# LoRA kernel: rank-16 products in plain fp32 instead of a two-part float32r split, with new A staging, B gather and Bx copies

A Trainium2 kernel in raw Bass, reviewed for correctness before it was run.

## The reference

~~~python
import numpy as np
import jax
import jax.numpy as jnp
def _softmax(x, axis=-1):
    return jax.nn.softmax(x, axis=axis)
def _gelu(x):
    return jax.nn.gelu(x, approximate=True)
def _silu(x):
    return jax.nn.silu(x)
def _sigmoid(x):
    return jax.nn.sigmoid(x)
def _layernorm(x, axis=-1, eps=1e-05):
    m = jnp.mean(x, axis=axis, keepdims=True)
    v = jnp.var(x, axis=axis, keepdims=True)
    return (x - m) / jnp.sqrt(v + eps)
def _scatter_add(tgt, idx, src, axis=0):
    return tgt.at[idx].add(src)
def _segment_sum(src, seg, n):
    return jax.ops.segment_sum(src, seg, n)
kernel_name = 'mk_cond_resid_d1_seqx_r4_3d6235'
def setup_inputs(seed: int=0):
    np.random.seed(seed)
    _w = jnp.asarray
    def _rec_inputs():
        import jax
        import jax.numpy as jnp
        _rk = jax.random.key(seed)
        x = -0.000125 + 0.9999 * jax.random.normal(jax.random.fold_in(_rk, 1), (64, 64, 1024), jnp.float32)
        _lenS = 64 - jax.random.randint(jax.random.fold_in(_rk, 7), (64,), 0, max(1, 64 // 4) + 1, jnp.int32)
        _lenS2 = 64 - jax.random.randint(jax.random.fold_in(_rk, 8), (64,), 0, max(1, 64 // 4) + 1, jnp.int32)
        itok_B_3_7 = jax.random.randint(jax.random.fold_in(_rk, 11), (64,), 3, 8, jnp.int32)
        return (x, itok_B_3_7)
    x, itok_B_3_7 = _rec_inputs()
    def _L0_cond_setup():
        import jax, jax.numpy as jnp
        import numpy as np
        RANK = 16
        ALPHA = 16.0
        SCALING = ALPHA / RANK
        N_ADAPTERS = 8
        IN_F = 1024
        OUT_F = 1024
        BATCH = 4
        SEQ = 512
        key = jax.random.key(seed)
        kx, ka, kb, ki = jax.random.split(key, 4)
        x = jax.random.normal(kx, (BATCH, SEQ, IN_F), dtype=jnp.float32)
        A = jax.random.normal(ka, (N_ADAPTERS, OUT_F, RANK), dtype=jnp.float32) * 0.02
        B = jax.random.normal(kb, (N_ADAPTERS, RANK, IN_F), dtype=jnp.float32) * 0.02
        adapter_ids = jax.random.randint(ki, (BATCH,), 0, N_ADAPTERS, dtype=jnp.int32)
        return {'x': x, 'A': A, 'B': B, 'adapter_ids': adapter_ids}
    _L0_cond_all = _L0_cond_setup()
    _L0_cond_in = {k: v for k, v in _L0_cond_all.items() if k in ('A', 'B')}
    del _L0_cond_all
    return {'x': x, 'itok_B_3_7': itok_B_3_7, 'L0_cond_A': _L0_cond_in['A'], 'L0_cond_B': _L0_cond_in['B']}
def reference(x, itok_B_3_7, L0_cond_A, L0_cond_B):
    import jax
    import jax.numpy as jnp
    def _L0_cond_ref(x, A, B, adapter_ids):
        import jax, jax.numpy as jnp
        import numpy as np
        RANK = 16
        ALPHA = 16.0
        SCALING = ALPHA / RANK
        N_ADAPTERS = 8
        IN_F = 1024
        OUT_F = 1024
        BATCH = 4
        SEQ = 512
        B_sel = B[adapter_ids]
        A_sel = A[adapter_ids]
        Bx = jnp.einsum('bni,bri->bnr', x, B_sel)
        out = jnp.einsum('bnr,bor->bno', Bx, A_sel)
        return out * SCALING
    x = x + _L0_cond_ref(x, L0_cond_A, L0_cond_B, itok_B_3_7)
    return x
_drawn_inputs = setup_inputs
def setup_inputs(seed=0):
    import zlib
    import numpy as np
    out = dict(_drawn_inputs(seed))
    spreads = {}
    factors = {}
    for name, (base, spread) in spreads.items():
        noise = np.random.default_rng([zlib.crc32(name.encode()), seed]).standard_normal(out[name].shape)
        drawn = base * np.exp(spread * noise) if base else spread * noise
        out[name] = jnp.asarray(drawn.astype(out[name].dtype))
    for name, factor in factors.items():
        out[name] = (out[name] * factor).astype(out[name].dtype)
    return out
~~~

## The kernel before

This version passed the check below.

~~~python
from contextlib import ExitStack
import numpy as np
import concourse.bass as bass
from concourse import mybir
def lora_kernel(nc: bass.Bass, x: bass.AP, ids: bass.AP, a_in: bass.AP, b_in: bass.AP, out: bass.AP):
    F32, F32R, I32 = mybir.dt.float32, mybir.dt.float32r, mybir.dt.int32
    ALU = mybir.AluOpType
    SEQS, SEQ, D = x.shape
    ADAPTERS, RANK, _ = b_in.shape
    P = 128
    CHUNKS = D // P
    PER_TILE = P // SEQ
    DUO_SEQS = 2 * PER_TILE
    DUOS = SEQS // DUO_SEQS
    TILES = 2 * DUOS
    BANK = 512
    HALF = CHUNKS // 2
    HALVES = D // BANK
    J = BANK // P
    QUAD = 2 * RANK
    K_UP = 4 * RANK
    UNITS = 4
    B_UNITS = 2
    A_BANKS = 4
    A_BY_ACT = (5, 7)
    A_BY_DVE = (0, 1, 2, 3, 4, 6)
    B_HOME, A_HOME, PARTS_HOME = TILES - 1, TILES - 2, TILES - 6
    B_OWN = CHUNKS * RANK
    WARM_UPS = 21
    GROUP = ADAPTERS // 2
    PAIR = 2
    PAIRS = ADAPTERS // PAIR
    rows = x.rearrange("s t d -> (s t) d").rearrange("(n p) d -> p n d", p=P)
    out_rows = out.rearrange("s t d -> (s t) d").rearrange("(n p) d -> p n d", p=P)
    LOADS = [(0, 1), (1, 2)] + [(t, t + 2) for t in range(2, TILES, 2)]
    LOAD_OF = {tile: n for n, (first, end) in enumerate(LOADS) for tile in range(first, end)}
    ctx = ExitStack()
    with ctx:
        def sb(name, shape, dt=F32):
            return ctx.enter_context(nc.sbuf_tensor(name, shape, dt))
        def pb(name, shape):
            return ctx.enter_context(nc.psum_tensor(name, shape, F32))
        def sem(name):
            return ctx.enter_context(nc.semaphore(name))
        x_all = sb("x_all", [P, TILES, D])
        id_row = sb("id_row", [1, SEQS], I32)
        b_table = sb("b_table", [P, ADAPTERS * B_OWN])
        a_table = sb("a_table", [P, ADAPTERS * BANK], F32R)
        ident = sb("ident", [P, P])
        x_t = [sb(f"x_t{i}", [P, CHUNKS, 2, P]) for i in range(2)]
        b_duo = [sb(f"b_duo{i}", [P, DUO_SEQS, CHUNKS, QUAD]) for i in range(2)]
        bx_parts = [sb(f"bx_parts{i}", [P, DUO_SEQS, P], F32R) for i in range(2)]
        a_duo = [sb(f"a_duo{i}", [P, DUO_SEQS, BANK], F32R) for i in range(2)]
        b_nat = x_all[:, B_HOME, :]
        a_nat = x_all[:, A_HOME, :].rearrange("p (a o) -> p a o", a=ADAPTERS)
        a_parts = (x_all[:, PARTS_HOME:A_HOME, :].rearrange("p n d -> p (n d)")
                   .rearrange("p (a j k) -> p a j k", a=ADAPTERS, j=J))
        t_bank = [pb(f"t_bank{i}", [P, BANK]) for i in range(2)]
        bx_bank = [pb(f"bx_bank{i}", [P, BANK]) for i in range(2)]
        y_banks = [pb(f"y_banks{i}", [P, D]) for i in range(2)]
        ids_loaded = sem("ids_loaded")
        a_loaded = [sem(f"a_loaded{g}") for g in range(2)]
        b_loaded = sem("b_loaded")
        x_loaded = [sem(f"x_loaded{n}") for n in range(len(LOADS))]
        stored = sem("stored")
        ident_steps = sem("ident_steps")
        parts_zeroed = sem("parts_zeroed")
        a_high_done = sem("a_high_done")
        a_rest_done = sem("a_rest_done")
        t_filled = sem("t_filled")
        t_copied = sem("t_copied")
        a_filled = sem("a_filled")
        a_copied_act = sem("a_copied_act")
        a_copied_dve = sem("a_copied_dve")
        a_gathered = sem("a_gathered")
        b_gathered = sem("b_gathered")
        bx_done = sem("bx_done")
        high_done = sem("high_done")
        rest_done = sem("rest_done")
        parts_done = sem("parts_done")
        y_filled = sem("y_filled")
        y_drained = sem("y_drained")
        block = ctx.enter_context(nc.Block())
        def a_bank(a):
            half = a % A_BANKS // 2
            return y_banks[a % 2][:, half * BANK:(half + 1) * BANK]
        def a_raw(pair):
            raw = a_nat[:, pair * PAIR:(pair + 1) * PAIR, :].rearrange("p a (o r) -> p (a o) r", r=RANK)
            return raw.unsqueeze(2).to_broadcast([P, PAIR * J * HALVES, 2, RANK])
        def a_part(pair, part):
            both = (a_parts[:, pair * PAIR:(pair + 1) * PAIR, :, :]
                    .rearrange("p a j (h e t r) -> p (a j h) e t r", h=HALVES, e=2, t=2))
            return both[:, :, :, part, :]
        def a_row(a):
            return a_table[:, a * BANK:(a + 1) * BANK]
        def own_tokens(duo, first_row, end_row):
            blocks = (bx_parts[duo % 2][first_row:end_row, :, :]
                      .rearrange("k (t s) (b n) -> k t (s b) n", t=2, b=PER_TILE))
            return blocks[:, :, 0::PER_TILE + 1, :]
        @block.sync
        def _(sp):
            for g in range(2):
                of = slice(g * GROUP, (g + 1) * GROUP)
                sp.dma_start(a_nat[:, of, :],
                             a_in.rearrange("a (p o) r -> p a (o r)", p=P)[:, of, :]).then_inc(a_loaded[g], 16)
            for n, (first, end) in enumerate(LOADS):
                if end > PARTS_HOME:
                    sp.wait_ge(a_filled, ADAPTERS)
                sp.dma_start(x_all[:, first:end, :], rows[:, first:end, :]).then_inc(x_loaded[n], 16)
            for tile in range(TILES):
                sp.wait_ge(y_drained, tile + 1)
                sp.dma_start(out_rows[:, tile, :], x_all[:, tile, :]).then_inc(stored, 16)
            sp.wait_ge(stored, 16 * TILES)
        @block.gpsimd
        def _(pool):
            nc.gpsimd.memset(ident[:, :], 0.0).then_inc(ident_steps, 1)
            pool.wait_ge(ident_steps, 1)
            nc.gpsimd.affine_select(out=ident[:, :], in_=ident[:, :], compare_op=ALU.not_equal, fill=1.0,
                                    base=0, pattern=[[-1, P]], channel_multiplier=1).then_inc(ident_steps, 1)
            for i in range(2):
                nc.gpsimd.memset(bx_parts[i][:, :, :].bitcast(F32), 0.0).then_inc(parts_zeroed, 1)
            pool.wait_ge(ids_loaded, 16)
            def adapters_of(duo):
                return nc.values_load_multi_w_load_instructions(
                    id_row[0:1, duo * DUO_SEQS:(duo + 1) * DUO_SEQS], engines=[pool.engine],
                    min_val=0, max_val=ADAPTERS - 1,
                    skip_runtime_bounds_check_because="the ids are indices of the adapters")[1]
            def gather_b(duo, adapters):
                if duo >= 2:
                    pool.wait_ge(bx_done, duo - 1)
                for k in range(DUO_SEQS):
                    last = nc.gpsimd.tensor_copy(b_duo[duo % 2][:, k, :, :].rearrange("p c (e r) -> p c e r", e=2),
                                                 b_table[:, bass.ds(adapters[k] * B_OWN, B_OWN)]
                                                 .rearrange("p (c r) -> p c r", c=CHUNKS).unsqueeze(2)
                                                 .to_broadcast([P, CHUNKS, 2, RANK]))
                last.then_inc(b_gathered, 1)
            def gather_a(duo, adapters):
                if duo >= 2:
                    pool.wait_ge(y_filled, 2 * (duo - 1))
                for k in range(DUO_SEQS):
                    last = nc.gpsimd.tensor_copy(a_duo[duo % 2][:, k, :],
                                                 a_table[:, bass.ds(adapters[k] * BANK, BANK)])
                last.then_inc(a_gathered, 1)
            pool.wait_ge(t_copied, B_UNITS)
            here = adapters_of(0)
            gather_b(0, here)
            for duo in range(DUOS):
                if duo + 1 < DUOS:
                    after = adapters_of(duo + 1)
                    gather_b(duo + 1, after)
                if duo == 0:
                    pool.wait_ge(a_copied_act, len(A_BY_ACT))
                    pool.wait_ge(a_copied_dve, len(A_BY_DVE))
                gather_a(duo, here)
                here = after
        @block.tensor
        def _(pe):
            pe.wait_ge(ident_steps, 2)
            for _ in range(WARM_UPS):
                nc.tensor.transpose(t_bank[0][:, 0:P], ident[:, :], ident[:, :])
            pe.wait_ge(b_loaded, 16)
            for unit in range(B_UNITS):
                for c in range(HALF):
                    last = nc.tensor.transpose(bx_bank[unit][:, c * P:(c + 1) * P],
                                               b_nat[:, (unit * HALF + c) * P:(unit * HALF + c + 1) * P], ident[:, :])
                last.then_inc(t_filled, 1)
            def a_unit(a):
                if a % PAIR == 0:
                    pe.wait_ge(a_rest_done, a // PAIR + 1)
                before = a - A_BANKS
                if before in A_BY_ACT:
                    pe.wait_ge(a_copied_act, A_BY_ACT.index(before) + 1)
                if before in A_BY_DVE:
                    pe.wait_ge(a_copied_dve, A_BY_DVE.index(before) + 1)
                filled = a_bank(a).rearrange("k (p j) -> k p j", j=J)
                for j in range(J):
                    last = nc.tensor.transpose(filled[:, :, j], a_parts[:, a, j, :], ident[:, :])
                last.then_inc(a_filled, 1)
            def transpose_unit(duo, unit):
                tile, half = unit // 2, unit % 2
                if unit == 0 or duo == 0 and half == 0:
                    pe.wait_ge(x_loaded[LOAD_OF[2 * duo + tile]], 16)
                if duo or unit >= 2:
                    pe.wait_ge(t_copied, B_UNITS + UNITS * duo + unit - 1)
                for c in range(HALF):
                    at = (half * HALF + c) * P
                    last = nc.tensor.transpose(t_bank[unit % 2][:, c * P:(c + 1) * P],
                                               x_all[:, 2 * duo + tile, at:at + P], ident[:, :])
                last.then_inc(t_filled, 1)
            def down(duo, first, end):
                if first == 0:
                    pe.wait_ge(b_gathered, duo + 1)
                pe.wait_ge(t_copied, B_UNITS + UNITS * duo + (3 if end <= HALF else 4))
                for c in range(first, end):
                    for k in range(DUO_SEQS):
                        tile, s = k // PER_TILE, k % PER_TILE
                        last = nc.tensor.matmul(bx_bank[duo % 2][k * QUAD:(k + 1) * QUAD, 0:SEQ],
                                                b_duo[duo % 2][:, k, c, :],
                                                x_t[duo % 2][:, c, tile, s * SEQ:(s + 1) * SEQ],
                                                start=(c == 0), stop=(c == CHUNKS - 1))
                if end == CHUNKS:
                    last.then_inc(bx_done, 1)
            def up(duo):
                pe.wait_ge(a_gathered, duo + 1)
                pe.wait_ge(parts_done, duo + 1)
                for tile in range(2):
                    if duo == 0:
                        pe.wait_ge(a_copied_act, len(A_BY_ACT))
                        pe.wait_ge(a_copied_dve, len(A_BY_DVE))
                    else:
                        pe.wait_ge(y_drained, 2 * (duo - 1) + tile + 1)
                    for s in range(PER_TILE):
                        for h in range(HALVES):
                            ranks = slice(h * K_UP, (h + 1) * K_UP)
                            k = tile * PER_TILE + s
                            last = nc.tensor.matmul(y_banks[tile][:, h * BANK:(h + 1) * BANK],
                                                    bx_parts[duo % 2][ranks, k, :], a_duo[duo % 2][ranks, k, :],
                                                    start=(s == 0), stop=(s == PER_TILE - 1))
                    last.then_inc(y_filled, 1)
            for a in range(A_BANKS):
                a_unit(a)
            transpose_unit(0, 0)
            transpose_unit(0, 1)
            a_unit(A_BANKS)
            a_unit(A_BANKS + 1)
            transpose_unit(0, 2)
            transpose_unit(0, 3)
            a_unit(A_BANKS + 2)
            a_unit(A_BANKS + 3)
            for duo in range(DUOS):
                if duo + 1 < DUOS:
                    transpose_unit(duo + 1, 0)
                    transpose_unit(duo + 1, 1)
                down(duo, 0, HALF)
                if duo + 1 < DUOS:
                    transpose_unit(duo + 1, 2)
                    transpose_unit(duo + 1, 3)
                down(duo, HALF, CHUNKS)
                if duo:
                    up(duo - 1)
            up(DUOS - 1)
        @block.scalar
        def _(act):
            act.dma_start(b_nat, b_in.rearrange("a r i -> (a r) i")).then_inc(b_loaded, 16)
            act.dma_start(id_row[:, :], ids.rearrange("(o s) -> o s", o=1)).then_inc(ids_loaded, 16)
            def double_parts(duo):
                act.wait_ge(rest_done, duo + 1)
                nc.scalar.copy(own_tokens(duo, K_UP, 2 * K_UP),
                               own_tokens(duo, 0, K_UP)).then_inc(parts_done, 1)
            for pair in range(PAIRS):
                if pair % 2 == 0:
                    act.wait_ge(a_loaded[pair // 2], 16)
                nc.scalar.copy(a_part(pair, 0).bitcast(F32R), a_raw(pair)).then_inc(a_high_done, 1)
            for unit in range(B_UNITS):
                act.wait_ge(t_filled, unit + 1)
                nc.scalar.copy(
                    b_table[:, :].rearrange("p (a c r) -> p c a r", a=ADAPTERS, c=CHUNKS)
                    [:, unit * HALF:(unit + 1) * HALF],
                    bx_bank[unit][:, :].rearrange("p (c a r) -> p c a r", c=HALF, a=ADAPTERS)).then_inc(t_copied, 1)
            def copy_x(duo, unit):
                tile, half = unit // 2, unit % 2
                act.wait_ge(t_filled, B_UNITS + UNITS * duo + unit + 1)
                nc.scalar.copy(x_t[duo % 2][:, half * HALF:(half + 1) * HALF, tile, :],
                               t_bank[unit % 2][:, :].rearrange("p (c n) -> p c n", c=HALF)).then_inc(t_copied, 1)
            def copy_a(a):
                act.wait_ge(a_filled, a + 1)
                nc.scalar.copy(a_row(a), a_bank(a)).then_inc(a_copied_act, 1)
            def split_high(duo):
                act.wait_ge(bx_done, duo + 1)
                if duo < 2:
                    act.wait_ge(parts_zeroed, duo + 1)
                else:
                    act.wait_ge(y_filled, 2 * (duo - 1))
                for k in range(DUO_SEQS):
                    s = k % PER_TILE
                    last = nc.scalar.copy(bx_parts[duo % 2][0:QUAD, k, s * SEQ:(s + 1) * SEQ],
                                          bx_bank[duo % 2][k * QUAD:(k + 1) * QUAD, 0:SEQ])
                last.then_inc(high_done, 1)
            for unit in range(UNITS):
                copy_x(0, unit)
            for a in A_BY_ACT:
                copy_a(a)
            for duo in range(DUOS):
                if duo + 1 < DUOS:
                    copy_x(duo + 1, 0)
                    copy_x(duo + 1, 1)
                if duo:
                    double_parts(duo - 1)
                if duo + 1 < DUOS:
                    copy_x(duo + 1, 2)
                    copy_x(duo + 1, 3)
                split_high(duo)
            double_parts(DUOS - 1)
        @block.vector
        def _(dve):
            for pair in range(PAIRS):
                dve.wait_ge(a_high_done, pair + 1)
                nc.vector.tensor_tensor(a_part(pair, 1).bitcast(F32R), a_raw(pair), a_part(pair, 0),
                                        ALU.subtract).then_inc(a_rest_done, 1)
            for a in A_BY_DVE:
                dve.wait_ge(a_filled, a + 1)
                nc.vector.tensor_copy(a_row(a), a_bank(a)).then_inc(a_copied_dve, 1)
            def split_rest(duo):
                dve.wait_ge(high_done, duo + 1)
                for k in range(DUO_SEQS):
                    s = k % PER_TILE
                    cols = slice(s * SEQ, (s + 1) * SEQ)
                    last = nc.vector.tensor_tensor(bx_parts[duo % 2][QUAD:K_UP, k, cols],
                                                   bx_bank[duo % 2][k * QUAD:(k + 1) * QUAD, 0:SEQ],
                                                   bx_parts[duo % 2][0:QUAD, k, cols], ALU.subtract)
                last.then_inc(rest_done, 1)
            def add_x(duo, tile):
                dve.wait_ge(y_filled, 2 * duo + tile + 1)
                here = x_all[:, 2 * duo + tile, :].rearrange("n (o h) -> n h o", h=HALVES)
                product = y_banks[tile][:, :].rearrange("n (h o) -> n h o", h=HALVES)
                nc.vector.tensor_tensor(here, product, here, ALU.add).then_inc(y_drained, 1)
            split_rest(0)
            for duo in range(1, DUOS):
                add_x(duo - 1, 0)
                split_rest(duo)
                add_x(duo - 1, 1)
            add_x(DUOS - 1, 0)
            add_x(DUOS - 1, 1)
def kernel(x, itok_B_3_7, L0_cond_A, L0_cond_B):
    import concourse.bacc as bacc
    from concourse.bass_utils import run_bass_kernel_spmd
    nc = bacc.Bacc("TRN2", target_bir_lowering=False, num_devices=1)
    arrays, args = {}, []
    for name, a in (("x", x), ("ids", itok_B_3_7), ("A", L0_cond_A), ("B", L0_cond_B)):
        a = np.ascontiguousarray(a)
        arrays[f"in_{name}"] = a
        args.append(nc.dram_tensor(f"in_{name}", a.shape, mybir.dt.from_np(a.dtype), kind="ExternalInput").ap())
    out = nc.dram_tensor("out_y", x.shape, mybir.dt.float32, kind="ExternalOutput").ap()
    lora_kernel(nc, *args, out)
    return run_bass_kernel_spmd(nc, [arrays], core_ids=[0]).results[0]["out_y"]
~~~

## The change

The change drops the high/rest float32r split and computes the up-projection as plain fp32 matmuls over 16 ranks. Zero-padded copies of A are staged so that each 32-row quadrant of the transposed table holds the ranks of one output half. `bx_sides` keeps the down-projection once in place and once with the two sequences of a tile swapped, so every matmul finds its operand in the quadrant of its A half. This removes the subtract passes, the doubled B gather and the block-diagonal Bx buffer, and leaves VectorE mainly with the residual add.

~~~diff
--- before.py
+++ after.py
@@ -2,9 +2,9 @@
 import numpy as np
 import concourse.bass as bass
 from concourse import mybir
 def lora_kernel(nc: bass.Bass, x: bass.AP, ids: bass.AP, a_in: bass.AP, b_in: bass.AP, out: bass.AP):
-    F32, F32R, I32 = mybir.dt.float32, mybir.dt.float32r, mybir.dt.int32
+    F32, I32 = mybir.dt.float32, mybir.dt.int32
     ALU = mybir.AluOpType
     SEQS, SEQ, D = x.shape
     ADAPTERS, RANK, _ = b_in.shape
     P = 128
@@ -16,21 +16,18 @@
     BANK = 512
     HALF = CHUNKS // 2
     HALVES = D // BANK
     J = BANK // P
-    QUAD = 2 * RANK
-    K_UP = 4 * RANK
+    QUAD = 32
     UNITS = 4
     B_UNITS = 2
     A_BANKS = 4
     A_BY_ACT = (5, 7)
     A_BY_DVE = (0, 1, 2, 3, 4, 6)
-    B_HOME, A_HOME, PARTS_HOME = TILES - 1, TILES - 2, TILES - 6
+    B_HOME, A_HOME, COPIES_HOME = TILES - 1, TILES - 2, TILES - 6
     B_OWN = CHUNKS * RANK
     WARM_UPS = 21
     GROUP = ADAPTERS // 2
-    PAIR = 2
-    PAIRS = ADAPTERS // PAIR
     rows = x.rearrange("s t d -> (s t) d").rearrange("(n p) d -> p n d", p=P)
     out_rows = out.rearrange("s t d -> (s t) d").rearrange("(n p) d -> p n d", p=P)
     LOADS = [(0, 1), (1, 2)] + [(t, t + 2) for t in range(2, TILES, 2)]
     LOAD_OF = {tile: n for n, (first, end) in enumerate(LOADS) for tile in range(first, end)}
@@ -44,18 +41,18 @@
             return ctx.enter_context(nc.semaphore(name))
         x_all = sb("x_all", [P, TILES, D])
         id_row = sb("id_row", [1, SEQS], I32)
         b_table = sb("b_table", [P, ADAPTERS * B_OWN])
-        a_table = sb("a_table", [P, ADAPTERS * BANK], F32R)
+        a_table = sb("a_table", [P, ADAPTERS * BANK])
         ident = sb("ident", [P, P])
         x_t = [sb(f"x_t{i}", [P, CHUNKS, 2, P]) for i in range(2)]
-        b_duo = [sb(f"b_duo{i}", [P, DUO_SEQS, CHUNKS, QUAD]) for i in range(2)]
-        bx_parts = [sb(f"bx_parts{i}", [P, DUO_SEQS, P], F32R) for i in range(2)]
-        a_duo = [sb(f"a_duo{i}", [P, DUO_SEQS, BANK], F32R) for i in range(2)]
+        b_duo = [sb(f"b_duo{i}", [P, DUO_SEQS, CHUNKS, RANK]) for i in range(2)]
+        bx_sides = [sb(f"bx_sides{i}", [P, PER_TILE, SEQ]) for i in range(2)]
+        a_duo = [sb(f"a_duo{i}", [P, DUO_SEQS, BANK]) for i in range(2)]
         b_nat = x_all[:, B_HOME, :]
         a_nat = x_all[:, A_HOME, :].rearrange("p (a o) -> p a o", a=ADAPTERS)
-        a_parts = (x_all[:, PARTS_HOME:A_HOME, :].rearrange("p n d -> p (n d)")
-                   .rearrange("p (a j k) -> p a j k", a=ADAPTERS, j=J))
+        a_copies = (x_all[:, COPIES_HOME:A_HOME, :].rearrange("p n d -> p (n d)")
+                    .rearrange("p (a j k) -> p a j k", a=ADAPTERS, j=J))
         t_bank = [pb(f"t_bank{i}", [P, BANK]) for i in range(2)]
         bx_bank = [pb(f"bx_bank{i}", [P, BANK]) for i in range(2)]
         y_banks = [pb(f"y_banks{i}", [P, D]) for i in range(2)]
         ids_loaded = sem("ids_loaded")
@@ -63,49 +60,41 @@
         b_loaded = sem("b_loaded")
         x_loaded = [sem(f"x_loaded{n}") for n in range(len(LOADS))]
         stored = sem("stored")
         ident_steps = sem("ident_steps")
-        parts_zeroed = sem("parts_zeroed")
-        a_high_done = sem("a_high_done")
-        a_rest_done = sem("a_rest_done")
+        copies_zeroed = sem("copies_zeroed")
+        a_copied = sem("a_copied")
         t_filled = sem("t_filled")
         t_copied = sem("t_copied")
         a_filled = sem("a_filled")
-        a_copied_act = sem("a_copied_act")
-        a_copied_dve = sem("a_copied_dve")
+        a_table_act = sem("a_table_act")
+        a_table_dve = sem("a_table_dve")
         a_gathered = sem("a_gathered")
         b_gathered = sem("b_gathered")
         bx_done = sem("bx_done")
-        high_done = sem("high_done")
-        rest_done = sem("rest_done")
-        parts_done = sem("parts_done")
+        bx_copied = sem("bx_copied")
         y_filled = sem("y_filled")
         y_drained = sem("y_drained")
         block = ctx.enter_context(nc.Block())
         def a_bank(a):
             half = a % A_BANKS // 2
             return y_banks[a % 2][:, half * BANK:(half + 1) * BANK]
-        def a_raw(pair):
-            raw = a_nat[:, pair * PAIR:(pair + 1) * PAIR, :].rearrange("p a (o r) -> p (a o) r", r=RANK)
-            return raw.unsqueeze(2).to_broadcast([P, PAIR * J * HALVES, 2, RANK])
-        def a_part(pair, part):
-            both = (a_parts[:, pair * PAIR:(pair + 1) * PAIR, :, :]
-                    .rearrange("p a j (h e t r) -> p (a j h) e t r", h=HALVES, e=2, t=2))
-            return both[:, :, :, part, :]
+        def a_raw(g):
+            return (a_nat[:, g * GROUP:(g + 1) * GROUP, :]
+                    .rearrange("p a (j h r) -> p (a j) h r", h=HALVES, r=RANK))
+        def a_copy(g, t):
+            return (a_copies[:, g * GROUP:(g + 1) * GROUP, :, :]
+                    .rearrange("p a j (t h e r) -> p (a j) t h e r", t=2, h=HALVES, e=2)[:, :, t, :, 0, :])
         def a_row(a):
             return a_table[:, a * BANK:(a + 1) * BANK]
-        def own_tokens(duo, first_row, end_row):
-            blocks = (bx_parts[duo % 2][first_row:end_row, :, :]
-                      .rearrange("k (t s) (b n) -> k t (s b) n", t=2, b=PER_TILE))
-            return blocks[:, :, 0::PER_TILE + 1, :]
         @block.sync
         def _(sp):
             for g in range(2):
                 of = slice(g * GROUP, (g + 1) * GROUP)
                 sp.dma_start(a_nat[:, of, :],
                              a_in.rearrange("a (p o) r -> p a (o r)", p=P)[:, of, :]).then_inc(a_loaded[g], 16)
             for n, (first, end) in enumerate(LOADS):
-                if end > PARTS_HOME:
+                if end > COPIES_HOME:
                     sp.wait_ge(a_filled, ADAPTERS)
                 sp.dma_start(x_all[:, first:end, :], rows[:, first:end, :]).then_inc(x_loaded[n], 16)
             for tile in range(TILES):
                 sp.wait_ge(y_drained, tile + 1)
@@ -116,10 +105,9 @@
             nc.gpsimd.memset(ident[:, :], 0.0).then_inc(ident_steps, 1)
             pool.wait_ge(ident_steps, 1)
             nc.gpsimd.affine_select(out=ident[:, :], in_=ident[:, :], compare_op=ALU.not_equal, fill=1.0,
                                     base=0, pattern=[[-1, P]], channel_multiplier=1).then_inc(ident_steps, 1)
-            for i in range(2):
-                nc.gpsimd.memset(bx_parts[i][:, :, :].bitcast(F32), 0.0).then_inc(parts_zeroed, 1)
+            nc.gpsimd.memset(a_copies[:, 0:GROUP, :, :], 0.0).then_inc(copies_zeroed, 1)
             pool.wait_ge(ids_loaded, 16)
             def adapters_of(duo):
                 return nc.values_load_multi_w_load_instructions(
                     id_row[0:1, duo * DUO_SEQS:(duo + 1) * DUO_SEQS], engines=[pool.engine],
@@ -128,12 +116,11 @@
             def gather_b(duo, adapters):
                 if duo >= 2:
                     pool.wait_ge(bx_done, duo - 1)
                 for k in range(DUO_SEQS):
-                    last = nc.gpsimd.tensor_copy(b_duo[duo % 2][:, k, :, :].rearrange("p c (e r) -> p c e r", e=2),
+                    last = nc.gpsimd.tensor_copy(b_duo[duo % 2][:, k, :, :],
                                                  b_table[:, bass.ds(adapters[k] * B_OWN, B_OWN)]
-                                                 .rearrange("p (c r) -> p c r", c=CHUNKS).unsqueeze(2)
-                                                 .to_broadcast([P, CHUNKS, 2, RANK]))
+                                                 .rearrange("p (c r) -> p c r", c=CHUNKS))
                 last.then_inc(b_gathered, 1)
             def gather_a(duo, adapters):
                 if duo >= 2:
                     pool.wait_ge(y_filled, 2 * (duo - 1))
@@ -148,10 +135,10 @@
                 if duo + 1 < DUOS:
                     after = adapters_of(duo + 1)
                     gather_b(duo + 1, after)
                 if duo == 0:
-                    pool.wait_ge(a_copied_act, len(A_BY_ACT))
-                    pool.wait_ge(a_copied_dve, len(A_BY_DVE))
+                    pool.wait_ge(a_table_act, len(A_BY_ACT))
+                    pool.wait_ge(a_table_dve, len(A_BY_DVE))
                 gather_a(duo, here)
                 here = after
         @block.tensor
         def _(pe):
@@ -164,18 +151,18 @@
                     last = nc.tensor.transpose(bx_bank[unit][:, c * P:(c + 1) * P],
                                                b_nat[:, (unit * HALF + c) * P:(unit * HALF + c + 1) * P], ident[:, :])
                 last.then_inc(t_filled, 1)
             def a_unit(a):
-                if a % PAIR == 0:
-                    pe.wait_ge(a_rest_done, a // PAIR + 1)
+                if a % GROUP == 0:
+                    pe.wait_ge(a_copied, a // GROUP + 1)
                 before = a - A_BANKS
                 if before in A_BY_ACT:
-                    pe.wait_ge(a_copied_act, A_BY_ACT.index(before) + 1)
+                    pe.wait_ge(a_table_act, A_BY_ACT.index(before) + 1)
                 if before in A_BY_DVE:
-                    pe.wait_ge(a_copied_dve, A_BY_DVE.index(before) + 1)
+                    pe.wait_ge(a_table_dve, A_BY_DVE.index(before) + 1)
                 filled = a_bank(a).rearrange("k (p j) -> k p j", j=J)
                 for j in range(J):
-                    last = nc.tensor.transpose(filled[:, :, j], a_parts[:, a, j, :], ident[:, :])
+                    last = nc.tensor.transpose(filled[:, :, j], a_copies[:, a, j, :], ident[:, :])
                 last.then_inc(a_filled, 1)
             def transpose_unit(duo, unit):
                 tile, half = unit // 2, unit % 2
                 if unit == 0 or duo == 0 and half == 0:
@@ -193,30 +180,30 @@
                 pe.wait_ge(t_copied, B_UNITS + UNITS * duo + (3 if end <= HALF else 4))
                 for c in range(first, end):
                     for k in range(DUO_SEQS):
                         tile, s = k // PER_TILE, k % PER_TILE
-                        last = nc.tensor.matmul(bx_bank[duo % 2][k * QUAD:(k + 1) * QUAD, 0:SEQ],
+                        last = nc.tensor.matmul(bx_bank[duo % 2][k * QUAD:k * QUAD + RANK, 0:SEQ],
                                                 b_duo[duo % 2][:, k, c, :],
                                                 x_t[duo % 2][:, c, tile, s * SEQ:(s + 1) * SEQ],
                                                 start=(c == 0), stop=(c == CHUNKS - 1))
                 if end == CHUNKS:
                     last.then_inc(bx_done, 1)
             def up(duo):
                 pe.wait_ge(a_gathered, duo + 1)
-                pe.wait_ge(parts_done, duo + 1)
+                pe.wait_ge(bx_copied, duo + 1)
                 for tile in range(2):
                     if duo == 0:
-                        pe.wait_ge(a_copied_act, len(A_BY_ACT))
-                        pe.wait_ge(a_copied_dve, len(A_BY_DVE))
+                        pe.wait_ge(a_table_act, len(A_BY_ACT))
+                        pe.wait_ge(a_table_dve, len(A_BY_DVE))
                     else:
                         pe.wait_ge(y_drained, 2 * (duo - 1) + tile + 1)
                     for s in range(PER_TILE):
                         for h in range(HALVES):
-                            ranks = slice(h * K_UP, (h + 1) * K_UP)
-                            k = tile * PER_TILE + s
-                            last = nc.tensor.matmul(y_banks[tile][:, h * BANK:(h + 1) * BANK],
-                                                    bx_parts[duo % 2][ranks, k, :], a_duo[duo % 2][ranks, k, :],
-                                                    start=(s == 0), stop=(s == PER_TILE - 1))
+                            ranks = slice((2 * tile + h) * QUAD, (2 * tile + h) * QUAD + RANK)
+                            last = nc.tensor.matmul(y_banks[tile][s * SEQ:(s + 1) * SEQ, h * BANK:(h + 1) * BANK],
+                                                    bx_sides[duo % 2][ranks, int(s != h), :],
+                                                    a_duo[duo % 2][ranks, tile * PER_TILE + s, :],
+                                                    start=True, stop=True)
                     last.then_inc(y_filled, 1)
             for a in range(A_BANKS):
                 a_unit(a)
             transpose_unit(0, 0)
@@ -242,86 +229,56 @@
         @block.scalar
         def _(act):
             act.dma_start(b_nat, b_in.rearrange("a r i -> (a r) i")).then_inc(b_loaded, 16)
             act.dma_start(id_row[:, :], ids.rearrange("(o s) -> o s", o=1)).then_inc(ids_loaded, 16)
-            def double_parts(duo):
-                act.wait_ge(rest_done, duo + 1)
-                nc.scalar.copy(own_tokens(duo, K_UP, 2 * K_UP),
-                               own_tokens(duo, 0, K_UP)).then_inc(parts_done, 1)
-            for pair in range(PAIRS):
-                if pair % 2 == 0:
-                    act.wait_ge(a_loaded[pair // 2], 16)
-                nc.scalar.copy(a_part(pair, 0).bitcast(F32R), a_raw(pair)).then_inc(a_high_done, 1)
-            for unit in range(B_UNITS):
-                act.wait_ge(t_filled, unit + 1)
-                nc.scalar.copy(
-                    b_table[:, :].rearrange("p (a c r) -> p c a r", a=ADAPTERS, c=CHUNKS)
-                    [:, unit * HALF:(unit + 1) * HALF],
-                    bx_bank[unit][:, :].rearrange("p (c a r) -> p c a r", c=HALF, a=ADAPTERS)).then_inc(t_copied, 1)
             def copy_x(duo, unit):
                 tile, half = unit // 2, unit % 2
                 act.wait_ge(t_filled, B_UNITS + UNITS * duo + unit + 1)
                 nc.scalar.copy(x_t[duo % 2][:, half * HALF:(half + 1) * HALF, tile, :],
                                t_bank[unit % 2][:, :].rearrange("p (c n) -> p c n", c=HALF)).then_inc(t_copied, 1)
             def copy_a(a):
                 act.wait_ge(a_filled, a + 1)
-                nc.scalar.copy(a_row(a), a_bank(a)).then_inc(a_copied_act, 1)
-            def split_high(duo):
+                nc.scalar.copy(a_row(a), a_bank(a)).then_inc(a_table_act, 1)
+            def copy_bx(duo):
                 act.wait_ge(bx_done, duo + 1)
-                if duo < 2:
-                    act.wait_ge(parts_zeroed, duo + 1)
-                else:
+                if duo >= 2:
                     act.wait_ge(y_filled, 2 * (duo - 1))
-                for k in range(DUO_SEQS):
-                    s = k % PER_TILE
-                    last = nc.scalar.copy(bx_parts[duo % 2][0:QUAD, k, s * SEQ:(s + 1) * SEQ],
-                                          bx_bank[duo % 2][k * QUAD:(k + 1) * QUAD, 0:SEQ])
-                last.then_inc(high_done, 1)
+                nc.scalar.copy(bx_sides[duo % 2][:, 0, :], bx_bank[duo % 2][:, 0:SEQ])
+                for tile in range(2):
+                    for s in range(PER_TILE):
+                        at, to = (2 * tile + s) * QUAD, (2 * tile + 1 - s) * QUAD
+                        last = nc.scalar.copy(bx_sides[duo % 2][to:to + RANK, 1, :],
+                                              bx_bank[duo % 2][at:at + RANK, 0:SEQ])
+                last.then_inc(bx_copied, 1)
             for unit in range(UNITS):
                 copy_x(0, unit)
             for a in A_BY_ACT:
                 copy_a(a)
             for duo in range(DUOS):
                 if duo + 1 < DUOS:
-                    copy_x(duo + 1, 0)
-                    copy_x(duo + 1, 1)
-                if duo:
-                    double_parts(duo - 1)
-                if duo + 1 < DUOS:
-                    copy_x(duo + 1, 2)
-                    copy_x(duo + 1, 3)
-                split_high(duo)
-            double_parts(DUOS - 1)
+                    for unit in range(UNITS):
+                        copy_x(duo + 1, unit)
+                copy_bx(duo)
         @block.vector
         def _(dve):
-            for pair in range(PAIRS):
-                dve.wait_ge(a_high_done, pair + 1)
-                nc.vector.tensor_tensor(a_part(pair, 1).bitcast(F32R), a_raw(pair), a_part(pair, 0),
-                                        ALU.subtract).then_inc(a_rest_done, 1)
+            nc.vector.memset(a_copies[:, GROUP:ADAPTERS, :, :], 0.0).then_inc(copies_zeroed, 1)
+            dve.wait_ge(copies_zeroed, 2)
+            for g in range(2):
+                dve.wait_ge(a_loaded[g], 16)
+                for t in range(2):
+                    last = nc.vector.tensor_copy(a_copy(g, t), a_raw(g))
+                last.then_inc(a_copied, 1)
             for a in A_BY_DVE:
                 dve.wait_ge(a_filled, a + 1)
-                nc.vector.tensor_copy(a_row(a), a_bank(a)).then_inc(a_copied_dve, 1)
-            def split_rest(duo):
-                dve.wait_ge(high_done, duo + 1)
-                for k in range(DUO_SEQS):
-                    s = k % PER_TILE
-                    cols = slice(s * SEQ, (s + 1) * SEQ)
-                    last = nc.vector.tensor_tensor(bx_parts[duo % 2][QUAD:K_UP, k, cols],
-                                                   bx_bank[duo % 2][k * QUAD:(k + 1) * QUAD, 0:SEQ],
-                                                   bx_parts[duo % 2][0:QUAD, k, cols], ALU.subtract)
-                last.then_inc(rest_done, 1)
+                nc.vector.tensor_copy(a_row(a), a_bank(a)).then_inc(a_table_dve, 1)
             def add_x(duo, tile):
                 dve.wait_ge(y_filled, 2 * duo + tile + 1)
-                here = x_all[:, 2 * duo + tile, :].rearrange("n (o h) -> n h o", h=HALVES)
-                product = y_banks[tile][:, :].rearrange("n (h o) -> n h o", h=HALVES)
+                here = x_all[:, 2 * duo + tile, :].rearrange("n (p j h) -> n p h j", h=HALVES, j=J)
+                product = y_banks[tile][:, :].rearrange("n (h p j) -> n p h j", h=HALVES, j=J)
                 nc.vector.tensor_tensor(here, product, here, ALU.add).then_inc(y_drained, 1)
-            split_rest(0)
-            for duo in range(1, DUOS):
-                add_x(duo - 1, 0)
-                split_rest(duo)
-                add_x(duo - 1, 1)
-            add_x(DUOS - 1, 0)
-            add_x(DUOS - 1, 1)
+            for duo in range(DUOS):
+                for tile in range(2):
+                    add_x(duo, tile)
 def kernel(x, itok_B_3_7, L0_cond_A, L0_cond_B):
     import concourse.bacc as bacc
     from concourse.bass_utils import run_bass_kernel_spmd
     nc = bacc.Bacc("TRN2", target_bir_lowering=False, num_devices=1)
~~~

## The check

The check is the build for the chip, then a run in the instruction-level simulator with its race detector on. The run must end, and the outputs must be finite and agree with the reference within bounds. The ways it can end:

A. it passes
B. a data race: two accesses to the same memory (SBUF, PSUM or DRAM) that nothing orders, a PSUM bank conflict among them
C. a semaphore race: a wait that different increments can meet, or an increment or clear that is not ordered with a wait and can change what the wait sees
D. deadlock or hang: instructions wait on each other for ever, whether the build finds the cycle, the simulator stops, or the run times out
E. NaN or inf turns up in an output or on the way
F. wrong values: finite, but they differ from the reference by more than the check allows
G. a read of memory that was never written or still holds another tile's data, or an access out of bounds
H. the build refuses the kernel: no space, an operand or instruction that the hardware rules do not allow, or a check of the builder such as low-precision accumulation
I. the chip stops the program with an error

## The review, before the run

Sizes: 64 sequences, 32 tiles, 16 duos, `UNITS` 4, `B_UNITS` 2, `QUAD` 32, `RANK` 16.

**`t_copied` and `b_table` (least trust).** PE still transposes B into `bx_bank[0..1]` and raises `t_filled` twice. The old ScalarE block answered with two copies from `bx_bank` into `b_table`, each with `.then_inc(t_copied, 1)`. That loop, `for unit in range(B_UNITS)`, is removed with the A splitting, and neither the new scalar block nor the new vector block replaces it. The only remaining `t_copied` increment is in `copy_x`, yet every wait still includes the offset `B_UNITS`.

Trace of the prologue:
- PE: the B transposes give `t_filled` = 2. After `a_unit(0..3)`, `transpose_unit(0, 0)` and `(0, 1)` need no `t_copied` and give 4.
- ACT: `copy_x(0, 0)` waits for 3 and `copy_x(0, 1)` for 4. Both run, so `t_copied` = 2.
- PE: `a_unit(4)` and `a_unit(5)` need `a_table_dve` 1 and 2, which VectorE supplies. `transpose_unit(0, 2)` then waits for `B_UNITS + UNITS * duo + unit - 1` = 3.
- ACT: `copy_x(0, 2)` waits for `t_filled` >= 5, which only `transpose_unit(0, 2)` can give.

PE holds for a third `t_copied` and ACT holds for a fifth `t_filled`. No other engine raises either, so this is a closed cycle. VectorE stops at adapter 6, SP stops at `a_filled` >= 8, and no output is stored.

**Pool in the meantime.** `pool.wait_ge(t_copied, B_UNITS)` is now met by the two x copies. `gather_b(0)` and `gather_b(1)` then copy rows of `b_table`, which nothing has written, so in the simulator they are NaN. No matmul consumes them before the stall. If the simulator objects to a copy of unwritten data, that report comes before the hang; otherwise the hang is what ends the run.

**Other places checked.**
- `copies_zeroed`: one increment each from Pool and VectorE, and VectorE waits for 2. Safe.
- `a_copied`: two increments, waits of 1 and 2 at a = 0 and 4. `a_raw` and `a_copy` are both [128, 16, 2, 16]. Safe.
- Tiles 26–31 as staging: loads with `end > COPIES_HOME` wait `a_filled` >= 8, which follows all reads of `a_copies`, `a_nat` and `b_nat`. Ordered.
- `bx_sides` reuse: `copy_bx` waits `y_filled` >= 2(duo-1), after `up(duo-2)`. Safe.
- `bx_bank` reuse: `down(duo+2)` waits for `copy_x(duo+2, 2)`, which follows `copy_bx(duo)` on in-order ScalarE. Earlier code also let the last increment cover earlier copies.
- `x_t` reuse: `copy_x(duo+2, ·)` follows `copy_bx(duo)`, which waited `bx_done`. Safe.
- `a_duo` and `b_duo` reuse: the `y_filled` and `bx_done` waits are unchanged and sufficient.
- `copy_bx` reads all 128 rows although `down` writes 16 of each 32. The others hold finite B transposes from the prologue, and `up` never uses them.
- Side selection: when s != h, side 1 at quadrant 2·tile+h holds sequence 1-h = s. Correct.
- Feature order: A's column is p·8 + j·2 + h, and `add_x` uses `(p j h)` against `(h p j)`. Correct.
- `up` writes rows 0–63 and 64–127 with `start=True`. These are separate quadrants, so neither clears the other. The Trainium skill's TensorE page lists start partition 96 among the legal row positions, so K=16 there should build.
- SBUF is about 186 KiB per partition, which fits. Full fp32 leaves no numerical worry.

The layout work closes. The missing B copies do not: they cost two increments of `t_copied` and the only writer of `b_table`.

Chances: A 1%, B 3%, C 3%, D 56%, E 14%, F 1%, G 18%, H 3%, I 1%.

Forecast: D

## The result

The version read memory that it had not written, or went out of bounds.

~~~text
RuntimeError: Attempt to read data for sbuf tensor b_table (id: 8) accessed memory that's uninitialized
~~~

## The repair

A later version passed the same check. Against the failing version:

~~~diff
--- before.py
+++ after.py
@@ -230,6 +230,12 @@
         def _(act):
             act.dma_start(b_nat, b_in.rearrange("a r i -> (a r) i")).then_inc(b_loaded, 16)
             act.dma_start(id_row[:, :], ids.rearrange("(o s) -> o s", o=1)).then_inc(ids_loaded, 16)
+            for unit in range(B_UNITS):
+                act.wait_ge(t_filled, unit + 1)
+                nc.scalar.copy(
+                    b_table[:, :].rearrange("p (a c r) -> p c a r", a=ADAPTERS, c=CHUNKS)
+                    [:, unit * HALF:(unit + 1) * HALF],
+                    bx_bank[unit][:, :].rearrange("p (c a r) -> p c a r", c=HALF, a=ADAPTERS)).then_inc(t_copied, 1)
             def copy_x(duo, unit):
                 tile, half = unit // 2, unit % 2
                 act.wait_ge(t_filled, B_UNITS + UNITS * duo + unit + 1)
~~~

## Why

**The fault.** The change deletes a loop from the ScalarE block together with the A splitting around it. The loop was `for unit in range(B_UNITS):`, which copied `bx_bank[unit]` into `b_table` with `.then_inc(t_copied, 1)`. It was the only writer of `b_table`. VectorE does not take it over, and no other engine writes that tensor.

The reader stays. On Pool, `gather_b` copies from `b_table[:, bass.ds(adapters[k] * B_OWN, B_OWN)]`, and no other code reads the table.

**Why the wait did not hold Pool back.** Pool runs `pool.wait_ge(t_copied, B_UNITS)` before `gather_b(0, here)`. The value 2 used to mean that both B copies were done. After the change only `copy_x` raises `t_copied`, and two of its calls reach 2:

- The two units of B transposes on PE bring `t_filled` to 2.
- `a_unit` for adapters 0 to 3 needs only `a_copied` >= 1, which VectorE supplies.
- `transpose_unit(0, 0)` and `transpose_unit(0, 1)` need no `t_copied`, because `if duo or unit >= 2:` is false. They bring `t_filled` to 4.
- `copy_x(0, 0)` waits for 2 + 0 + 0 + 1 = 3 and `copy_x(0, 1)` waits for 4. Both run, so `t_copied` is 2.

Pool passes with nothing in the table, and its first copy, k = 0 of `gather_b(0, here)`, reads bytes that were never written. The simulator stops with "accessed memory that's uninitialized" for `b_table`. The message names only the tensor; the instruction follows from code order.

**The stall behind it.** The same deletion also starves PE. In PE's stream, `transpose_unit(0, 2)` waits for `t_copied` >= 2 + 0 + 2 - 1 = 3 and only then issues the transposes that raise `t_filled` to 5. In ScalarE's stream, `copy_x(0, 2)` first waits for `t_filled` >= 5, and its copy is the next thing that could raise `t_copied` to 3. Each waits for the other.

The unwritten read came first because Pool was still free to run at `t_copied` = 2. A simulator that let the read pass should have ended in this stall (not run).

**The repair.** It puts the loop back, ahead of every `copy_x` call in ScalarE's stream. The two copies cover `[:, unit * HALF:(unit + 1) * HALF]` for unit 0 and 1, so all eight chunks of every adapter are written. ScalarE's first two increments of `t_copied` are again the B copies, so Pool's wait for 2 means a full table.

`copy_x(0, 0)` then gives the third increment, which is what `transpose_unit(0, 2)` needs, so the `B_UNITS` offsets are right again. This cures the fault: it restores the data and the count, and no check is bypassed.

The staging in `a_copies`, `bx_sides`, the 16-rank matmuls in `up` and the new order in `add_x` had no part in it. The repair leaves them untouched and the repaired version passed.

## On a chip

Yes, by the code: Pool would gather whatever bytes lay in `b_table`, and PE and ScalarE would then hold on the unmeetable `t_copied` and `t_filled` waits, so no output would be stored. The Trainium skill's page "Debugging Trainium Hangs" lists unsatisfiable semaphore waits among the usual causes of a hang; this version was not run on a chip.

## The review in hindsight

The review named the cause exactly: the deleted copy loop, the lost increments and the unwritten `b_table`. It chose D where the result was G.

The step that went wrong is the weighing after the sentence "If the simulator objects to a copy of unwritten data, that report comes before the hang; otherwise the hang is what ends the run." The sentence is right, but it left the condition open, and the review then put 56% on the hang. Those weights lean towards a plain copy of unwritten SBUF passing, in line with the remark "No matmul consumes them before the stall."

Its own trace already held the order. Pool's wait is met at `t_copied` = 2, while PE stalls on 3, and two waiting engines do not keep a third from running on. Pool could still run, and its next tensor copy read a tensor with no writer at all. That read was the earlier event, and G deserved more weight than 18%.

The checks of staging, buffer reuse, side selection and feature order agree with the repaired version, which passed with those parts unchanged.

## What to carry to other kernels

When a change deletes a block, list for each removed instruction the tensor it wrote and the semaphore it raised, and find the new writer and the new increment for each one that is still read or waited on. A semaphore shared by two kinds of work can still reach its count after one kind is gone, so a wait that passes does not show that the intended data exists. When one deletion leaves both an unwritten read and a wait cycle, order the two by counting: if an engine can still reach the bad read, a simulator that refuses unwritten reads can stop there before the stall ends the run, while a chip, which has no such check in the pages used here, may show just the hang.
